# A change to a kernel

A Trainium2 kernel in raw Bass. Each change is traced through the code before it is run; then its result is given, and at the end why.

## The inputs

The reference program's inputs, by name, type and shape:

~~~text
x: float32 [32, 128, 128]
cond_1024: float32 [32, 128]
ctx_1024: float32 [32, 77, 128]
L0_xcond_W_mod: float32 [128, 768]
L0_xcond_b_mod: float32 [768]
L0_xcond_W_qkv: float32 [128, 384]
L0_xcond_b_qkv: float32 [384]
L0_xcond_W_proj: float32 [128, 128]
L0_xcond_b_proj: float32 [128]
L0_xcond_W_qc: float32 [128, 128]
L0_xcond_b_qc: float32 [128]
L0_xcond_W_kvc: float32 [128, 256]
L0_xcond_b_kvc: float32 [256]
L0_xcond_W_cproj: float32 [128, 128]
L0_xcond_b_cproj: float32 [128]
L0_xcond_W_mlp1: float32 [128, 512]
L0_xcond_b_mlp1: float32 [512]
L0_xcond_W_mlp2: float32 [512, 128]
L0_xcond_b_mlp2: float32 [128]
~~~

## The kernel

This version passes the check below. Parts that the changes do not touch are left out, as marked.

~~~python
from contextlib import ExitStack
import concourse.bass as bass
from concourse import mybir
B, T, C = 32, 128, 128
H, D = 16, 8
S = 77
F = 512
G = 2
NPAIR = B // G
GT, GS = G * T, G * S
NF = F // 128
MG = 4
# ... lines 13 to 24 left out
NM = H // 2
def self_max(t):
    return ("here", t) if t < NU else None
def cross_max(t):
    return ("back2", t - NU) if t >= NU else None
def cross_exp(t):
    return ("back3", t - 1) if 1 <= t <= NU else None
def self_exp(t):
    return ("here", t - NU - 1) if t > NU else ("back1", NU - 1) if t == 0 else None
def cross_pv(t):
    return ("back3", t - 2) if 2 <= t <= NU + 1 else None
def self_pv(t):
    return ("here", t - NU - 2) if t > NU + 1 else ("back1", NU - 2 + t) if t <= 1 else None
def ring(*streams):
    return [(n, *f(t)) for t in range(BEATS) for n, f in streams if f(t)]
# ... lines 40 to 52 stand in the diff
        self.i, self.k = i, k
        self.n = 2 * i + k
        self.par = k % 2
        self.turn = i + k // 2
    def exists(self):
        return not isinstance(self.n, int) or 0 <= self.n < NPAIR
    def first(self, m=1):
        return isinstance(self.n, int) and self.n < m
    def shift(self, d):
        return Pair(self.i, self.k + d)
class Slot:
    def __init__(self, i, k):
        here = Pair(i, k)
        self.pairs = {"far": here.shift(2), "ahead": here.shift(1), "here": here,
                      "back1": here.shift(-1), "back2": here.shift(-2), "back3": here.shift(-3),
                      "back4": here.shift(-4)}
        self.i, self.k = i, k
    def pair(self, whose):
        p = self.pairs[whose]
        return p if p.exists() else None
    def unit(self, use):
        return (self.pair(use[0]), use[1]) if use and self.pair(use[0]) else None
# ... lines 75 to 89 left out
    def job_before(self, name):
        names = [m[0] for m in MISC]
        slot, at = self, names.index(name)
        for _ in range(4 * len(MISC)):
# ... lines 94 to 97 left out
            if bank == BANK[name] and slot.pairs[whose].exists():
# ... lines 99 to 102 left out
def slots(engine, emit, between=None):
# ... lines 104 to 112 left out
def block_kernel(nc, x, cond, ctx, w_mod, b_mod, w_qkv, b_qkv, w_proj, b_proj, w_qc, b_qc, w_kvc, b_kvc,
# ... lines 114 to 117 left out
    with es:
        def sb(name, shape, dt=f32):
            return es.enter_context(nc.sbuf_tensor(name, shape, dt))
        def pairbuf(name, shape, dt=f32):
            return [sb(f"{name}{i}", shape, dt) for i in range(2)]
        sems = {}
# ... lines 124 to 127 left out
        ctx_sb = sb("ctx_sb", [S, B, C])
# ... lines 129 to 139 left out
        bdh = sb("bdh", [C, 4])
# ... lines 141 to 153 left out
        qk_st = pairbuf("qk_st", [128, NM, 2, GT], bf16)
        qkc_st = pairbuf("qkc_st", [128, NM, 2, GT], bf16)
# ... lines 156 to 158 left out
        for kind, rows in (("x", T), ("ctx", S), ("x1", T)):
            ln[kind] = dict(rows=rows, stats=sb(f"{kind}_stats", [rows, G, 6]), mv=sb(f"{kind}_mv", [rows, G, 2]),
                            ve=sb(f"{kind}_ve", [rows, G]), rstd=sb(f"{kind}_rstd", [rows, G]),
                            xn=sb(f"{kind}_n", [rows, G, C]))
        xmT = sb("xmT", [C, GT])
        cT = sb("cT", [C, GS])
        x1T = sb("x1T", [C, GT])
        qkp = sb("qkp", [C, 2, 3, GT], bf16)
        qkcp = sb("qkcp", [C, 2, 3, GT], bf16)
        qkr = sb("qkr", [C, 2, GT])
        qcx = sb("qcx", [C, GT])
        kcx = sb("kcx", [C, GS])
        qcr = sb("qcr", [C, GT])
        kcr = sb("kcr", [C, GS])
        mx = sb("mx", [T, G, H])
        mxc = sb("mxc", [T, G, H])
        nm = sb("nm", [T, G, 2, H], bf16)
        nmc = sb("nmc", [T, G, 2, H], bf16)
        nmT = sb("nmT", [2 * H, G, T], bf16)
# ... lines 178 to 185 left out
        oT = sb("oT", [C, GT])
        ocT = sb("ocT", [C, GT])
# ... lines 188 to 202 left out
        hT = [t[:].rearrange("p h a t -> p (h a t)").bitcast(f32)[:, 0:NF * MG * T].rearrange(
            "p (k t) -> p k t", k=NF) for t in qk_st]
# ... lines 205 to 209 left out
        ps_misc = [es.enter_context(nc.psum_tensor(f"ps_misc{i}", [128, 512], f32)) for i in range(3)]
        ps_nt, ps_y, ps_yt = ps_misc[2], ps_o, ps_misc[0]
        ps_h = [wide[k // 2][:, k % 2] for k in range(4)]
        for name in ("w_in wm_in wq_in bm_in bd_in b_in bc_in b1_in w12_in wc_in x_in0 x_in1 x_in2 x_in3 x_in4 c_in0 c_in1 c_in2 c_in3 c_in4 z_pool z_dve zq_set zk_set zv_set zvc_set "
                     "pad_set id_set wdh_set wdc_set cond_t condT_set "
                     "tanh_set sig_set silu_set mod_ps mod_set bo_ps bo_set gb_set gsrc_set g1_set gr_set g2_set g3_set g_ps g_set sel_set "
                     "xt_ps qk_ps v_ps ctxt_ps kvc_ps proj_ps x1t_ps qc_ps projc_ps mts_ps mtc_ps "
                     "smax_ps smaxc_ps st_ps stc_ps pv_ps pvc_ps ot_ps obt_ps oct_ps obct_ps "
                     "xmT_set qk0_set v_set cT_set kvc0_set x1T_set qc0_set exp_set expc_set "
                     "sum_set sumc_set oT_set ocT_set "
                     "qch_set kch_set gbc_ps gbc_set wg_set qkr_set kcr_set qcr_set mx_set mxc_set nmh_set nm_set nmch_set nmc_set nmT_set "
                     "nmcT_set rden_set o_set rdenc_set oc_set x1_set x2_set "
                     "qk1_set qk2_set kc1_set kc2_set qc1_set qc2_set "
# ... lines 223 to 228 left out
        for kind in ln:
            for what in ("stats", "mv", "ve", "rstd", "n"):
                sem(f"{kind}_{what}_set")
        def w(eng, name, value):
            eng.wait_ge(sems[name], value)
        def hold(eng, name, value):
            eng.wait_ge(sems[name], value)
            eng.sem_inc(sems[f"held_{eng.engine.name}"], 1)
        EMPTIED = {"max_c1": ("nmcT_set", lambda p: 2 * p.n + 2), "proj_c": ("x2_set", lambda p: p.n + 1),
                   "ctx_t": ("cT_set", lambda p: p.n + 1), "x_t": ("xmT_set", lambda p: p.n + 1),
                   "max_s0": ("nmT_set", lambda p: 2 * p.n + 1), "o_t": ("o_set", lambda p: p.n + 1),
                   "v": ("v_set", lambda p: p.n + 1), "ob_t": ("oT_set", lambda p: p.n + 1),
                   "qk": ("qkr_set", lambda p: p.n + 1), "max_s1": ("nmT_set", lambda p: 2 * p.n + 2),
                   "proj": ("x1_set", lambda p: p.n + 1), "kv_c": ("kvc0_set", lambda p: p.n + 1),
                   "max_c0": ("nmcT_set", lambda p: 2 * p.n + 1), "oc_t": ("oc_set", lambda p: p.n + 1),
                   "x1_t": ("x1T_set", lambda p: p.n + 1), "obc_t": ("ocT_set", lambda p: p.n + 1),
                   "q_c": ("qc0_set", lambda p: p.n + 1)}
# ... lines 246 to 253 left out
        key_parts = [qkcp[:, 1, n].rearrange("c (b k) -> c b k", b=G)[:, :, 0:S] for n in range(3)]
        u32 = mybir.dt.uint32
        block = es.enter_context(nc.Block())
        @block.sync
        def _(sp):
            def o_rows(src):
                return src.rearrange("(j r m) c -> r j m c", r=2, m=2 * D)
            def halves(n, src, at, name):
                for s_ in range(2):
                    sp.dma_start(bdh[HALF * s_:HALF * (s_ + 1), n:n + 1],
                                 src[at:at + C].rearrange("(m s d o) -> s d m o", s=2, d=D, o=1)[s_]
                                 ).then_inc(sems[name], 16)
            def load_x(n):
                lo, hi = PIECES[n:n + 2]
                sp.dma_start(xs[:, lo:hi], x[lo:hi].rearrange("b t c -> t b c")).then_inc(sems[f"x_in{n}"], 16)
            def load_c(n):
                lo, hi = PIECES[n:n + 2]
                sp.dma_start(ctx_sb[:, lo:hi], ctx[lo:hi].rearrange("b t c -> t b c")).then_inc(sems[f"c_in{n}"], 16)
            sp.dma_start(cond_sb[:], cond).then_inc(sems["wm_in"], 16)
            sp.dma_start(wmod_sb[:], w_mod).then_inc(sems["wm_in"], 16)
            load_x(0)
            sp.dma_start(wqkv_sb[:], w_qkv).then_inc(sems["wq_in"], 16)
            load_x(1)
            for r in range(2):
                sp.dma_start(wcproj_sb[r * C // 2:(r + 1) * C // 2], o_rows(w_cproj)[r]).then_inc(sems["w_in"], 16)
            for dst, src in ((wqc_sb, w_qc), (wkvc_sb, w_kvc)):
                sp.dma_start(dst[:], src).then_inc(sems["wc_in"], 16)
            load_c(0)
            def stack(dst, parts, name, last):
                for c, (a, b) in enumerate(COMBOS):
                    if max(a, b) == last:
                        sp.dma_start(dst[c:128:ROWSTEP], parts[:].rearrange("c a p t -> c (a p) t")[:, a:b + 4:b + 3 - a]
                                     ).then_inc(sems[name], 16)
            def max_rows(dst, b, src, name):
                for r in range(2):
                    sp.dma_start(dst[KROWS + r:128:HALF, :, 0, b * T:(b + 1) * T],
                                 src[r * H:(r + 1) * H, b]).then_inc(sems[name], 16)
            def slot(s):
                a, h, f, e = (s.pair(n) for n in ("ahead", "here", "back2", "back3"))
                if f:
                    if f.first(2):
                        w(sp, "zq_set", 4)
                        w(sp, "zk_set", 4)
                    hold(sp, "kc2_set", f.n + 1)
                    hold(sp, "qch_set", f.n + 1)
                    if not f.first(2):
                        w(sp, "stc_ps", 2 * NU * (f.n - 1))
                    stack(qkc_st[f.par], qkcp, f"qkc_in{f.par}", 0)
                if e:
                    w(sp, "nmcT_set", 2 * e.n + 2)
                    max_rows(qkc_st[e.par], 1, nmcT, f"mc_in{e.par}1")
                if f:
                    w(sp, "qc1_set", f.n + 1)
# ... lines 307 to 315 stand in the diff
                        w(sp, "zk_set", a.n + 1)
                    hold(sp, "qk0_set", a.n + 1)
                    if not a.first(2):
# ... lines 319 to 331 stand in the diff
            def between(s):
                if s == -1:
                    with nc.allow_non_contiguous_dma(reason="bias columns"):
                        halves(2, b_qc, 0, "bc_in")
                        halves(3, b_kvc, 0, "bc_in")
                    load_c(1)
                    load_x(2)
                if s == 0:
                    load_x(3)
                    load_c(2)
                if s == 1:
                    load_x(4)
                    load_c(3)
                    load_c(4)
                if s == 1:
                    with nc.allow_non_contiguous_dma(reason="bias columns"):
                        sp.dma_start(b1_sb[:], b_mlp1.rearrange("(k c) -> c k", k=NF)).then_inc(sems["b1_in"], 16)
                    sp.dma_start(w1_sb[:], w_mlp1).then_inc(sems["w12_in"], 16)
                    sp.dma_start(w2_sb[:], w_mlp2.rearrange("(k f) c -> f k c", k=NF)).then_inc(sems["w12_in"], 16)
            slots(sp, slot, between)
            def store(g, par):
                w(sp, "m_out_set", g + 1)
# ... lines 354 to 356 left out
                sp.dma_start(dst, src).then_inc(sems[f"out{par}"], 16)
            with sp.Fori(0, NGRP // 2) as i:
                store(2 * i, 0)
                store(2 * i + 1, 1)
            w(sp, "out0", 16 * (NGRP // 2))
            w(sp, "out1", 16 * (NGRP // 2))
        @block.gpsimd
        def _(pool):
# ... lines 365 to 373 left out
            for par in range(2):
                nc.gpsimd.memset(qk_st[par][:, :, 1].bitcast(u32), 0x3F803F80).then_inc(sems["zk_set"], 1)
# ... lines 376 to 383 left out
            for vt in vc_m:
                for s_ in range(2):
                    last = nc.gpsimd.memset(vt[0:S].rearrange("t b (m s) n -> t (b m) s n", s=2)[
                        :, :, s_, 2 * D * s_ + D:2 * D * s_ + D + 1], 1.0)
            last.then_inc(sems["zvc_set"], 1)
            def rstd(kind, p):
                L = ln[kind]
                w(pool, f"{kind}_mv_set", p.n + 1)
                nc.gpsimd.tensor_tensor(L["ve"][:], L["mv"][:, :, 1], eps_sb[0:L["rows"], 0:G],
                                        ALU.add).then_inc(sems[f"{kind}_ve_set"], 1)
                w(pool, f"{kind}_ve_set", p.n + 1)
                if not p.first():
                    w(pool, f"{kind}_n_set", p.n)
                nc.gpsimd.tensor_tensor(L["rstd"][:], L["ve"][:], mhalf[0:L["rows"], 0:G],
                                        ALU.pow).then_inc(sems[f"{kind}_rstd_set"], 1)
            def halves(p, rest, dst, name):
                nc.gpsimd.tensor_copy(dst[1], rest).then_inc(sems[f"{name}1_set"], 1)
                w(pool, f"{name}1_set", p.n + 1)
                nc.gpsimd.tensor_tensor(dst[2], rest, dst[1], ALU.subtract).then_inc(sems[f"{name}2_set"], 1)
            def parts(p, whole, dst, rest, ready, name, loaded):
# ... lines 404 to 408 left out
                hold(pool, ready, p.n + 1)
                nc.gpsimd.tensor_copy(dst[0], whole).then_inc(sems[f"{name}h_set"], 1)
                w(pool, f"{name}h_set", p.n + 1)
                nc.gpsimd.tensor_tensor(rest, whole, dst[0], ALU.subtract).then_inc(sems[f"{name}r_set"], 1)
                hold(pool, f"{name}r_set", p.n + 1)
                halves(p, rest, dst, name)
            def split_max(p, b, mxt, nmt, counted, high, both, taken):
                if not p.first():
                    w(pool, taken, 2 * p.n + b - 1)
                hold(pool, counted, NU * p.n + 2 * b + 2)
                nc.gpsimd.tensor_copy(nmt[:, b, 0], mxt[:, b]).then_inc(sems[high], 1)
                w(pool, high, 2 * p.n + b + 1)
                nc.gpsimd.tensor_tensor(nmt[:, b, 1], mxt[:, b], nmt[:, b, 0], ALU.subtract).then_inc(sems[both], 1)
# ... lines 422 to 425 left out
                nc.gpsimd.tensor_tensor(m_rstd[:], m_ve[:], mhalf[:, 0:MG], ALU.pow).then_inc(sems["m_rstd_set"], 1)
            def gated(p):
                if p.first():
                    w(pool, "gbc_set", 2 * NF)
                else:
                    w(pool, "proj_ps", p.n)
                nc.gpsimd.tensor_tensor(selp[:], sel[:, batches(p)], ones[:, 0:G], ALU.mult)
                nc.gpsimd.tensor_tensor(wg[:], wproj_sb[:].unsqueeze(1).to_broadcast([C, G, C]), gate_bc[:, batches(p)],
                                        ALU.mult).then_inc(sems["wg_set"], 1)
            def slot(s):
                far, a, h, d, f = (s.pair(n) for n in ("far", "ahead", "here", "back1", "back2"))
                if f:
# ... lines 438 to 462 stand in the diff
                if f:
                    split_max(f, 1, mxc, nmc, "mxc_set", "nmch_set", "nmc_set", "mtc_ps")
                if a and a.first():
                    pool.wait_ge(sems["wc_in"], 16 * 2)
                    for n, src in ((2, wqc_sb), (3, wkvc_sb)):
                        for s_ in range(2):
                            last = nc.gpsimd.tensor_copy(
                                wdh[:, n, HALF * s_:HALF * (s_ + 1)].rearrange("c (d m) -> c d m", d=D),
                                src[:, 0:C].rearrange("c (m s d) -> c s d m", s=2, d=D)[:, s_])
                        last.then_inc(sems["wdc_set"], 1)
                    for par in range(2):
                        nc.gpsimd.memset(qkc_st[par][:, :, 1].bitcast(u32), 0).then_inc(sems["z_pool"], 1)
                    nc.gpsimd.memset(qkcp[:].bitcast(u32), 0).then_inc(sems["pad_set"], 1)
                    pool.wait_ge(sems["z_pool"], 8)
                    for par in range(2):
                        nc.gpsimd.memset(qkc_st[par][:, :, 1].rearrange("c m (b k) -> c m b k", b=G)[:, :, :, 0:S],
# ... lines 479 to 483 left out
        def _(dve):
            for st in qk_st:
                nc.vector.memset(st[:, :, 0].bitcast(u32), 0).then_inc(sems["zq_set"], 1)
# ... lines 487 to 494 left out
            def tables(ks, n):
                dve.wait_ge(sems["mod_ps"], n)
                dve.wait_ge(sems["bm_in"], 16)
                for k in ks:
                    last = nc.vector.tensor_scalar(mod[:, k], ps_max[:, int(k < 2), k * B:(k + 1) * B], bmod_sb[:, k:k + 1],
                                                   1.0 if k in (1, 4) else 0.0, ALU.add, ALU.add)
                last.then_inc(sems["mod_set"], 1)
# ... lines 502 to 517 left out
                dve.wait_ge(sems["mod_set"], 2)
# ... lines 519 to 538 left out
            def stats(kind, p, src):
                L = ln[kind]
                for b in range(G):
                    last = nc.vector.bn_stats(L["stats"][:, b], src(b))
                last.then_inc(sems[f"{kind}_stats_set"], 1)
            def aggregate(kind, p):
                L = ln[kind]
                hold(dve, f"{kind}_stats_set", p.n + 1)
                for b in range(G):
                    last = nc.vector.bn_aggr(L["mv"][:, b], L["stats"][:, b])
                last.then_inc(sems[f"{kind}_mv_set"], 1)
            def normalise(kind, p, src, taken):
                L = ln[kind]
                w(dve, f"{kind}_rstd_set", p.n + 1)
                if not p.first():
                    w(dve, taken, p.n)
                for b in range(G):
                    last = nc.vector.tensor_scalar(L["xn"][:, b], src(b), L["mv"][:, b, 0:1], L["rstd"][:, b:b + 1],
                                                   ALU.subtract, ALU.mult)
                last.then_inc(sems[f"{kind}_n_set"], 1)
            def arrived(name, p, pieces):
                if isinstance(p.n, int) and p.n in pieces:
                    for n in pieces[p.n]:
                        dve.wait_ge(sems[f"{name}{n}"], 16)
            def x_of(p):
                return lambda b: xs[:, batch(p, b)].rearrange("t o c -> t (o c)")
            def ctx_of(p):
                return lambda b: ctx_sb[:, batch(p, b)].rearrange("t o c -> t (o c)")
# ... lines 567 to 574 left out
            def attention_out(p, kind, job, ready, rden_name, name, taken):
                src = ps_misc[BANK[job]][:].rearrange("q (r m x) -> q r m x", r=2 * G, x=2 * D)
# ... lines 577 to 584 left out
            def rest(psum, bias, part, dst):
                return nc.vector.scalar_tensor_tensor(dst, psum, bias, part, ALU.add, ALU.subtract)
            def residual(p, ready, job, name):
                w(dve, ready, p.n + 1)
                nc.vector.tensor_tensor(xs[:, batches(p)], xs[:, batches(p)],
                                        ps_misc[BANK[job]][:, 0:GT].rearrange("t (b c) -> t b c", b=G),
                                        ALU.add).then_inc(sems[name], 1)
# ... lines 592 to 596 left out
            def m_norm(g, par, first=False):
                if not first:
                    hold(dve, "m_n_set", g)
# ... lines 600 to 602 left out
                hold(dve, "m_stats_set", g + 1)
# ... lines 604 to 606 left out
                if not first and not (isinstance(g, int) and g < 2):
                    hold(dve, "m_nt_ps", g - 1)
# ... lines 609 to 615 left out
                if not first:
                    w(dve, f"out{par}", 16 * (g // 2) if isinstance(g, int) else 8 * (g - par))
                nc.vector.tensor_tensor(m_out[par][:], xs[:, group(g)],
                                        ps_yt[:, :].rearrange("t (b c) -> t b c", b=MG), ALU.add).then_inc(sems["m_out_set"], 1)
            def slot(s):
                far, a, h, d, f, e, z = (s.pair(n) for n in ("far", "ahead", "here", "back1", "back2", "back3", "back4"))
                for t in range(BEATS):
                    if t == 3 and s.last(2):
                        dve.wait_ge(sems["x2_set"], NPAIR - 3)
                        m_norm(0, 0, True)
                    if t == 0 and s.last(1):
                        m_norm(1, 1)
                    if t == 1 and z:
# ... lines 629 to 639 stand in the diff
                        attention_out(e, "c", "oc_t", "oct_ps", "rdenc_set", "oc_set", "obct_ps")
                    use = s.unit(self_max(t))
                    if use:
                        maxima(*use, "smax_ps", mx, T, "mx_set", "nm_set")
# ... lines 644 to 667 stand in the diff
                        if far.first():
# ... lines 669 to 674 stand in the diff
                    gate_rows()
            slots(dve, slot)
            dve.wait_ge(sems["x2_set"], NPAIR)
            m_norm(2, 0)
            m_residual(0, 0, True)
            m_norm(3, 1)
            m_residual(1, 1, True)
            with dve.Fori(1, NGRP // 2 - 1) as i:
                m_norm(2 * i + 2, 0)
                m_residual(2 * i, 0)
                m_norm(2 * i + 3, 1)
                m_residual(2 * i + 1, 1)
            m_residual(NGRP - 2, 0)
            m_residual(NGRP - 1, 1)
        @block.scalar
        def _(act):
            def o_rows(src):
                return src.rearrange("(j r m) c -> r j m c", r=2, m=2 * D)
            def halves(n, src, at, name):
                for s_ in range(2):
                    act.dma_start(bdh[HALF * s_:HALF * (s_ + 1), n:n + 1],
# ... lines 696 to 721 left out
            def empty_max(p, b, job, ready, dst, name, loaded):
                w(act, ready, 2 * p.n + b + 1)
                if not p.first():
                    q = p.shift(-1)
                    w(act, f"{loaded}{q.par}{b}", 16 * 2 * (q.turn + 1))
                nc.scalar.activation(dst[:, b], ps_misc[BANK[job]][:].bitcast(bf16)[0:2 * H, 0:T],
                                     ACT.Copy).then_inc(sems[name], 1)
# ... lines 729 to 734 left out
            def copy(dst, src, ready, p, name, taken):
                w(act, ready, p.n + 1)
                if not p.first():
                    w(act, taken, p.n)
                nc.scalar.activation(dst, src, ACT.Copy).then_inc(sems[name], 1)
# ... lines 740 to 764 left out
            def slot(s):
                a, h, d, f, e, z = (s.pair(n) for n in ("ahead", "here", "back1", "back2", "back3", "back4"))
                for t in range(BEATS):
                    if t == 6 and s.last(2):
                        m_modulate(0, 0, True)
                    if t == 3 and s.last(1):
                        m_modulate(1, 1)
                    if t == 5 and s.last(1):
                        m_gelu(0, 0, range(0, 2))
                    if t == 0 and z:
                        copy(ocT[:], ps_misc[BANK["obc_t"]][:, 0:GT], "obct_ps", z, "ocT_set", "projc_ps")
                    if t == 0 and f:
                        w(act, "qc_ps", f.n + 1)
                        if f.first():
                            act.wait_ge(sems["bc_in"], 16 * 4)
                        else:
                            w(act, "qcr_set", f.n)
                        nc.scalar.activation(qcx[:], ps_misc[BANK["q_c"]][:, 0:GT], ACT.Identity,
# ... lines 783 to 791 stand in the diff
                        else:
                            w(act, "v_ps", a.n)
                            w(act, "qk_ps", a.n)
                        for b in range(G):
                            last = nc.scalar.activation(xmT[:, b * T:(b + 1) * T],
# ... lines 797 to 807 stand in the diff
                            act.wait_ge(sems["bd_in"], 16 * 4)
                        else:
                            q = a.shift(-1)
                            w(act, f"qk_in{q.par}", 16 * NCMB * (q.turn + 1))
# ... lines 812 to 817 stand in the diff
                        w(act, "kvc_ps", d.n + 1)
                        src = ps_misc[BANK["kv_c"]]
                        if d.first():
                            act.wait_ge(sems["zvc_set"], 1)
                            act.wait_ge(sems["bc_in"], 16 * 4)
                        else:
                            w(act, "kcr_set", d.n)
                        nc.scalar.activation(kcx[:], src[:, 0:GS], ACT.Identity, bias=bdh[:, 3:4])
                        if not d.first(2):
                            w(act, "pvc_ps", NU * (d.n - 1))
                        values(vc_m[d.par], S, src[0:S, GS:GS + G * C]).then_inc(sems["kvc0_set"], 1)
                    if t == 7 and d:
                        w(act, "x1t_ps", d.n + 1)
                        nc.scalar.activation(x1T[:], ps_misc[BANK["x1_t"]][:, 0:GT], ACT.Copy).then_inc(sems["x1T_set"], 1)
                    if t == 7 and f:
                        empty_max(f, 0, "max_c0", "mtc_ps", nmcT, "nmcT_set", "mc_in")
                    use = s.unit(self_exp(t))
                    if use:
                        exps(*use, "st_ps", p_s, "exp_set", "pv_ps")
                    use = s.unit(cross_exp(t))
                    if use:
                        exps(*use, "stc_ps", p_c, "expc_set", "pvc_ps")
                    if t == 1 and d:
# ... lines 841 to 847 stand in the diff
                        if not a.first(2):
                            w(act, "pv_ps", NU * (a.n - 1))
                        values(v_m[a.par], T, ps_misc[BANK["v"]][:, 0:G * C]).then_inc(sems["v_set"], 1)
                    if t == 5 and e:
                        sums(e, "c", ps_o, "pvc_ps", "sumc_set", "oct_ps")
                if a and a.first():
                    for n in range(4):
                        spread(n, ps_st[:, n % 2])
                if s.last(1):
                    m_gelu(0, 0, range(2, NF))
            slots(act, slot)
            m_gate(0, 0)
# ... lines 860 to 873 left out
        def _(pe):
# ... lines 875 to 883 left out
            def bank(s, name):
# ... lines 885 to 889 left out
                return ps_misc[BANK[name]]
            def scores(p, u, st, keys, counted):
                b, r = divmod(u, 2)
                for j in range(4):
                    for s_ in range(2):
                        lo, m = HALF * s_, 2 * j + r
                        last = mm(ps_max[:, s_, j * T:j * T + keys], st[p.par][lo:lo + KROWS, m, 0, b * T:(b + 1) * T],
                                  st[p.par][lo:lo + KROWS, m, 1, b * T:b * T + keys], start=True, stop=True)
                        if j == 3:
                            last.then_inc(sems[counted], 1)
            def scores_t(p, u, st, counted):
                b, r = divmod(u, 2)
                for j in range(4):
                    for s_ in range(2):
                        lo, m = HALF * s_, 2 * j + r
                        last = mm(ps_st[:, s_, j * T:(j + 1) * T], st[p.par][lo:lo + HALF, m, 1, b * T:(b + 1) * T],
                                  st[p.par][lo:lo + HALF, m, 0, b * T:(b + 1) * T], start=True, stop=True)
# ... lines 907 to 938 left out
                last.then_inc(sems["m_nt_ps"], 1)
# ... lines 940 to 947 left out
                       stop=True).then_inc(sems["m_h_ps"], 1)
            def m_down(g, par, first=False):
                if not first:
                    w(pe, "m_y_set", g)
                for k in range(NF):
                    w(pe, "m_hT_set", NF * g + k + 1)
                    last = mm(ps_y[:, :], w2_sb[:, k], hT[par][:, k], start=(k == 0), stop=(k == NF - 1))
                last.then_inc(sems["m_y_ps"], 1)
            def m_back(g, par, first=False):
                w(pe, "m_y_set", g + 1)
                if not first:
                    w(pe, "m_out_set", g)
                for b in range(MG):
# ... lines 961 to 967 stand in the diff
                    dst = bank(s, job)
                    w(pe, f"{kind}_n_set", p.n + 1)
                    for b in range(G):
                        last = tr(dst[:, b * rows:(b + 1) * rows], ln[kind]["xn"][:, b], ident[0:rows, 0:rows])
                    last.then_inc(sems[counted], 1)
                def flip(job, p, srcs, ready, counted):
                    dst = bank(s, job)
                    w(pe, ready, p.n + 1)
                    for n, src in enumerate(srcs):
                        last = tr(dst[:, n * 128:(n + 1) * 128], src, ident[:])
                    last.then_inc(sems[counted], 1)
                def flip_sums(job, kind, p, ready, counted):
# ... lines 980 to 983 left out
                def project(job, p, weights, src, ready, counted, cols=GT):
# ... lines 985 to 992 left out
                for t in range(BEATS):
                    use = s.unit(self_max(t))
                    if use:
# ... lines 996 to 999 left out
                        scores(p, u, qk_st, T, "smax_ps")
                    use = s.unit(cross_max(t))
                    if use:
# ... lines 1003 to 1006 left out
                        scores(p, u, qkc_st, S, "smaxc_ps")
                    use = s.unit(self_exp(t))
                    if use:
# ... lines 1010 to 1013 left out
                        if u % 2 == 0:
                            w(pe, f"m_in{p.par}{u // 2}", 16 * 2 * (p.turn + 1))
                        scores_t(p, u, qk_st, "st_ps")
                    use = s.unit(cross_exp(t))
                    if use:
# ... lines 1019 to 1022 left out
                        scores_t(p, u, qkc_st, "stc_ps")
# ... lines 1024 to 1054 left out
                            m_up(0, 0, True, (t - 3,))
                        if t == 7:
                            m_up(1, 1, chunks=range(0, 2))
                    if t == 0 and e:
                        max_t("max_c1", e, 1, nmc, "nmc_set", "mtc_ps")
                    if t == 0 and z:
                        dst = bank(s, "proj_c")
                        w(pe, "ocT_set", z.n + 1)
                        for i in range(0, T, 32):
                            mm(dst[i:i + 32, 0:G * C], ones[:, i:i + 32], g_rows[:, 2].unsqueeze(1).to_broadcast([128, G, C]),
                               start=True, stop=False)
                        for b in range(G):
                            for i in range(0, T, 32):
# ... lines 1068 to 1077 stand in the diff
                        flip_sums("o_t", "s", d, "sum_set", "ot_ps")
                    def rows_v():
                        dst = bank(s, "v")
                        for b in range(G):
                            last = mm(dst[:, b * C:(b + 1) * C], xmT[:, b * T:(b + 1) * T], wqkv_sb[:, 2 * C:3 * C],
                                      start=True, stop=True)
                        last.then_inc(sems["v_ps"], 1)
                    def rows_qk():
                        dst = bank(s, "qk")
                        if a.first():
# ... lines 1088 to 1106 stand in the diff
                        dst = bank(s, "proj")
                        w(pe, "oT_set", d.n + 1)
                        w(pe, "wg_set", d.n + 1)
                        for b in range(G):
                            for i in range(0, T, 32):
                                mm(dst[i:i + 32, b * C:(b + 1) * C], selp[:, b:b + 1].to_broadcast([128, 32]), g_rows[:, 1],
                                   start=True, stop=False)
                            for i in range(0, T, 32):
                                last = mm(dst[i:i + 32, b * C:(b + 1) * C], oT[:, b * T + i:b * T + i + 32], wg[:, b],
                                          start=False, stop=True)
                        last.then_inc(sems["proj_ps"], 1)
                    if t == 5 and d:
                        dst = bank(s, "kv_c")
                        w(pe, "cT_set", d.n + 1)
                        if d.first():
                            pe.wait_ge(sems["wdc_set"], 2)
                        for i in range(0, C, 32):
                            mm(dst[i:i + 32, 0:GS], wdh[:, 3, i:i + 32], cT[:], start=True, stop=True)
                        for b in range(G):
                            for i in range(0, S, 32):
                                n = min(32, S - i)
                                last = mm(dst[i:i + n, GS + b * C:GS + (b + 1) * C], cT[:, b * S + i:b * S + i + n],
                                          wkvc_sb[:, C:2 * C], start=True, stop=True)
                        last.then_inc(sems["kvc_ps"], 1)
                    if t == 6 and f:
                        max_t("max_c0", f, 0, nmc, "nmc_set", "mtc_ps")
                    if t == 6 and e:
                        flip_sums("oc_t", "c", e, "sumc_set", "oct_ps")
                    if t == 6 and d:
                        transposed("x1_t", "x1", d, T, "x1t_ps")
                    if t == 7 and e:
# ... lines 1138 to 1143 stand in the diff
                    pe.wait_ge(sems["mod_set"], 2)
                    pe.wait_ge(sems["w_in"], 16 * 4)
                    pe.wait_ge(sems["b_in"], 16 * 7)
                    mm(ps_max[:, 1, 0:1], wproj_sb[:], bv_sb[:, 0:1], start=True, stop=True)
                    mm(ps_max[:, 1, 1:2], wcproj_sb[:], bv_sb[:, 1:2], start=True, stop=True).then_inc(sems["bo_ps"], 1)
                    pe.wait_ge(sems["g3_set"], 1)
                    rows = ps_max[:, 1].bitcast(bf16)
                    for n in range(2):
                        for i in range(3):
                            tr(rows[i * B:(i + 1) * B, (n + 1) * C:(n + 2) * C], g3[:, i, n * B:(n + 1) * B], ident16[:])
                    tr(rows[0:3, 3 * C:4 * C], g3[:, :, 2 * B], ident16[:]).then_inc(sems["g_ps"], 1)
                    for n in range(4):
                        spread(n, ps_st[:, n % 2])
# ... lines 1157 to 1195 left out
~~~

## The check

Each version is built for the chip and then run in the instruction-level simulator with its race detector on. The run must end, and the outputs must be finite and agree with the reference within bounds. A version can fail by a data race, a semaphore race, a deadlock, NaN or inf, wrong values, a read of memory that it has not written, or a refusal by the build. The simulator fills memory that was never written with NaN and refuses most reads of bytes that still belong to an earlier tile.

## Change 1, to the kernel above

~~~diff
--- before.py
+++ after.py
@@ -40,13 +40,13 @@
 MAX_RING = ring(("self", self_max), ("cross", cross_max))
 EXP_RING = ring(("self", self_exp), ("cross", cross_exp))
 MISC = [("max_c1", "back3", 0), ("proj_c", "back4", 1),
-        ("ctx_t", "back1", 2), ("x_t", "ahead", 0),
-        ("max_s0", "here", 1), ("o_t", "back1", 2), ("v", "ahead", 0),
-        ("ob_t", "back1", 1), ("qk", "ahead", 2),
-        ("max_s1", "here", 0), ("proj", "back1", 1),
-        ("kv_c", "back1", 2),
-        ("max_c0", "back2", 0), ("oc_t", "back3", 1), ("x1_t", "back1", 2),
-        ("obc_t", "back3", 0), ("q_c", "back1", 1)]
+        ("qk", "ahead", 0),
+        ("max_s0", "here", 2), ("o_t", "back1", 1),
+        ("ob_t", "back1", 2), ("ctx_t", "back1", 0), ("v", "ahead", 1),
+        ("max_s1", "here", 0), ("proj", "back1", 2),
+        ("kv_c", "back1", 1),
+        ("max_c0", "back2", 0), ("oc_t", "back3", 2), ("x1_t", "back1", 1),
+        ("obc_t", "back3", 0), ("q_c", "back1", 1), ("x_t", "far", 2)]
 BANK = {name: bank for name, _, bank in MISC}
 class Pair:
     def __init__(self, i, k):
@@ -307,9 +307,6 @@
                     stack(qkc_st[f.par], qkcp, f"qkc_in{f.par}", 1)
                     w(sp, "qc2_set", f.n + 1)
                     stack(qkc_st[f.par], qkcp, f"qkc_in{f.par}", 2)
-                if h:
-                    w(sp, "nmT_set", 2 * h.n + 1)
-                    max_rows(qk_st[h.par], 0, nmT, f"m_in{h.par}0")
                 if a:
                     if a.first(2):
                         w(sp, "zq_set", a.n + 1)
@@ -319,13 +316,16 @@
                         w(sp, "st_ps", 2 * NU * (a.n - 1))
                     stack(qk_st[a.par], qkp, f"qk_in{a.par}", 0)
                 if h:
-                    w(sp, "nmT_set", 2 * h.n + 2)
-                    max_rows(qk_st[h.par], 1, nmT, f"m_in{h.par}1")
+                    w(sp, "nmT_set", 2 * h.n + 1)
+                    max_rows(qk_st[h.par], 0, nmT, f"m_in{h.par}0")
                 if a:
                     w(sp, "qk1_set", a.n + 1)
                     stack(qk_st[a.par], qkp, f"qk_in{a.par}", 1)
                     w(sp, "qk2_set", a.n + 1)
                     stack(qk_st[a.par], qkp, f"qk_in{a.par}", 2)
+                if h:
+                    w(sp, "nmT_set", 2 * h.n + 2)
+                    max_rows(qk_st[h.par], 1, nmT, f"m_in{h.par}1")
                 if f:
                     w(sp, "nmcT_set", 2 * f.n + 1)
                     max_rows(qkc_st[f.par], 0, nmcT, f"mc_in{f.par}0")
@@ -438,25 +438,26 @@
                     parts(f, qcx[:], [qkcp[:, 0, n] for n in range(3)], qcr[:], "qc0_set", "qc", "qkc_in")
                 if s.last(2):
                     m_rstd_step(0)
+                if far:
+                    rstd("x", far)
                 if h:
                     split_max(h, 0, mx, nm, "mx_set", "nmh_set", "nm_set", "mts_ps")
-                    rstd("ctx", h)
                 if d:
                     gated(d)
-                if h:
-                    split_max(h, 1, mx, nm, "mx_set", "nmh_set", "nm_set", "mts_ps")
                 if a:
                     if not a.first():
                         q = a.shift(-1)
                         w(pool, f"qk_in{q.par}", 16 * NCMB * (q.turn + 1))
                     hold(pool, "qkr_set", a.n + 1)
                     halves(a, qkr[:], [qkp[:, :, n] for n in range(3)], "qk")
+                if h:
+                    split_max(h, 1, mx, nm, "mx_set", "nmh_set", "nm_set", "mts_ps")
                 if d:
                     rstd("x1", d)
                 if f:
                     split_max(f, 0, mxc, nmc, "mxc_set", "nmch_set", "nmc_set", "mtc_ps")
-                if far:
-                    rstd("x", far)
+                if h:
+                    rstd("ctx", h)
                 if d:
                     parts(d, kcx[:].rearrange("c (b k) -> c b k", b=G), key_parts,
                           kcr[:].rearrange("c (b k) -> c b k", b=G), "kvc0_set", "kc", "qkc_in")
@@ -629,11 +630,6 @@
                         residual(z, "projc_ps", "proj_c", "x2_set")
                     if t == 3 and d:
                         attention_out(d, "s", "o_t", "ot_ps", "rden_set", "o_set", "obt_ps")
-                    if t == 5 and d:
-                        residual(d, "proj_ps", "proj", "x1_set")
-                        hold(dve, "x1_set", d.n + 1)
-                        stats("x1", d, x_of(d))
-                        aggregate("x1", d)
                     if t == 6 and d:
                         normalise("x1", d, x_of(d), "x1t_ps")
                     if t == 7 and e:
@@ -644,24 +640,7 @@
                     use = s.unit(cross_max(t))
                     if use:
                         maxima(*use, "smaxc_ps", mxc, S, "mxc_set", "nmc_set")
-                    if t == 4 and a:
-                        w(dve, "qk0_set", a.n + 1)
-                        if not a.first():
-                            w(dve, "qk2_set", a.n)
-                        rest(ps_misc[BANK["qk"]][:, 0:GT], bdh[:, 0:1], qkp[:, 0, 0], qkr[:, 0])
-                        rest(ps_misc[BANK["qk"]][:, GT:2 * GT], bdh[:, 1:2], qkp[:, 1, 0],
-                             qkr[:, 1]).then_inc(sems["qkr_set"], 1)
-                    if t == 0 and a:
-                        normalise("x", a, x_of(a), "xt_ps")
-                        if a.first():
-                            tables(range(2, 6), 2)
-                            for st in qkc_st:
-                                nc.vector.memset(st[:, :, 0].bitcast(u32), 0).then_inc(sems["zq_set"], 1)
-                    if t == 2 and h:
-                        arrived("c_in", h, {0: (0,), 1: (1,), 3: (2, 3, 4)})
-                        stats("ctx", h, ctx_of(h))
-                        aggregate("ctx", h)
-                    if t == 1 and far:
+                    if t == 0 and far:
                         arrived("x_in", far, {0: (0,), 1: (1,), 4: (2,), 5: (3, 4)})
                         stats("x", far, x_of(far))
                         aggregate("x", far)
@@ -669,6 +648,28 @@
                             key_sums()
                             tables(range(2), 1)
                             head_columns()
+                    if t == 2 and a:
+                        w(dve, "qk0_set", a.n + 1)
+                        if not a.first():
+                            w(dve, "qk2_set", a.n)
+                        rest(ps_misc[BANK["qk"]][:, 0:GT], bdh[:, 0:1], qkp[:, 0, 0], qkr[:, 0])
+                        rest(ps_misc[BANK["qk"]][:, GT:2 * GT], bdh[:, 1:2], qkp[:, 1, 0],
+                             qkr[:, 1]).then_inc(sems["qkr_set"], 1)
+                    if t == 4 and d:
+                        residual(d, "proj_ps", "proj", "x1_set")
+                        hold(dve, "x1_set", d.n + 1)
+                        stats("x1", d, x_of(d))
+                        aggregate("x1", d)
+                    if t == 5 and h:
+                        arrived("c_in", h, {0: (0,), 1: (1,), 3: (2, 3, 4)})
+                        stats("ctx", h, ctx_of(h))
+                        aggregate("ctx", h)
+                    if t == 6 and far:
+                        normalise("x", far, x_of(far), "xt_ps")
+                        if far.first():
+                            tables(range(2, 6), 2)
+                            for st in qkc_st:
+                                nc.vector.memset(st[:, :, 0].bitcast(u32), 0).then_inc(sems["zq_set"], 1)
                     if t == 7 and h:
                         normalise("ctx", h, ctx_of(h), "ctxt_ps")
                 if a and a.first():
@@ -783,9 +784,7 @@
                                              bias=bdh[:, 2:3]).then_inc(sems["qc0_set"], 1)
                     if t == 1 and e:
                         empty_max(e, 1, "max_c1", "mtc_ps", nmcT, "nmcT_set", "mc_in")
-                    if t == 2 and d:
-                        copy(cT[:], ps_misc[BANK["ctx_t"]][:, 0:GS], "ctxt_ps", d, "cT_set", "kvc_ps")
-                    if t == 2 and a:
+                    if t == 1 and a:
                         w(act, "xt_ps", a.n + 1)
                         if a.first():
                             act.wait_ge(sems["mod_set"], 1)
@@ -797,11 +796,7 @@
                                                         ps_misc[BANK["x_t"]][:, b * T:(b + 1) * T], ACT.Identity,
                                                         bias=column(mod[:, 0], a, b), scale=column(mod[:, 1], a, b))
                         last.then_inc(sems["xmT_set"], 1)
-                    if t == 3 and h:
-                        empty_max(h, 0, "max_s0", "mts_ps", nmT, "nmT_set", "m_in")
-                    if t == 4 and d:
-                        copy(oT[:], ps_misc[BANK["ob_t"]][:, 0:GT], "obt_ps", d, "oT_set", "proj_ps")
-                    if t == 4 and a:
+                    if t == 2 and a:
                         w(act, "qk_ps", a.n + 1)
                         src = ps_misc[BANK["qk"]]
                         if a.first():
@@ -812,6 +807,12 @@
                         nc.scalar.activation(qkp[:, 0, 0], src[:, 0:GT], ACT.Identity, bias=bdh[:, 0:1])
                         nc.scalar.activation(qkp[:, 1, 0], src[:, GT:2 * GT], ACT.Identity,
                                              bias=bdh[:, 1:2]).then_inc(sems["qk0_set"], 1)
+                    if t == 3 and h:
+                        empty_max(h, 0, "max_s0", "mts_ps", nmT, "nmT_set", "m_in")
+                    if t == 4 and d:
+                        copy(oT[:], ps_misc[BANK["ob_t"]][:, 0:GT], "obt_ps", d, "oT_set", "proj_ps")
+                    if t == 4 and d:
+                        copy(cT[:], ps_misc[BANK["ctx_t"]][:, 0:GS], "ctxt_ps", d, "cT_set", "kvc_ps")
                     if t == 5 and h:
                         empty_max(h, 1, "max_s1", "mts_ps", nmT, "nmT_set", "m_in")
                     if t == 6 and d:
@@ -841,7 +842,7 @@
                         sums(d, "s", ps_o, "pv_ps", "sum_set", "ot_ps")
                     if t < 4 and h and h.first():
                         spread(4 + t, ps_st[:, t % 2])
-                    if t == 3 + (a.first() if a else 0) and a:
+                    if t == 4 and a:
                         w(act, "v_ps", a.n + 1)
                         if a.first():
                             act.wait_ge(sems["zv_set"], 1)
@@ -961,7 +962,7 @@
                     last = tr(ps_yt[:, b * C:(b + 1) * C], m_y[par][:, b * T:(b + 1) * T], ident[:])
                 last.then_inc(sems["m_yt_ps"], 1)
             def slot(s):
-                a, h, d, f, e, z = (s.pair(n) for n in ("ahead", "here", "back1", "back2", "back3", "back4"))
+                far, a, h, d, f, e, z = (s.pair(n) for n in ("far", "ahead", "here", "back1", "back2", "back3", "back4"))
                 max_read = {"self": "mx_set", "cross": "mxc_set"}
                 exp_read = {"self": "exp_set", "cross": "expc_set"}
                 def transposed(job, kind, p, rows, counted):
@@ -1068,10 +1069,6 @@
                                 last = mm(dst[i:i + 32, b * C:(b + 1) * C], ocT[:, b * T + i:b * T + i + 32], wcproj_sb[:],
                                           start=False, stop=(b == G - 1))
                         last.then_inc(sems["projc_ps"], 1)
-                    if t == 1 and d:
-                        transposed("ctx_t", "ctx", d, S, "ctxt_ps")
-                    if t == 1 and a:
-                        transposed("x_t", "x", a, T, "xt_ps")
                     if t == 2 and h:
                         max_t("max_s0", h, 0, nm, "nm_set", "mts_ps")
                     if t == 2 and d:
@@ -1088,19 +1085,14 @@
                             pe.wait_ge(sems["wdh_set"], 1)
                         mm(dst[:, 0:GT], wdh[:, 0], xmT[:], start=True, stop=True)
                         mm(dst[:, GT:2 * GT], wdh[:, 1], xmT[:], start=True, stop=True).then_inc(sems["qk_ps"], 1)
-                    if t == 2 and a:
+                    if t == 1 and a:
                         w(pe, "xmT_set", a.n + 1)
-                        if a.first():
-                            rows_qk()
-                        else:
-                            rows_v()
+                        rows_qk()
                     if t == 3 and d:
                         flip_out("ob_t", "s", d, "o_set", "obt_ps")
+                        transposed("ctx_t", "ctx", d, S, "ctxt_ps")
                     if t == 3 and a:
-                        if a.first():
-                            rows_v()
-                        else:
-                            rows_qk()
+                        rows_v()
                     if t == 4 and h:
                         max_t("max_s1", h, 1, nm, "nm_set", "mts_ps")
                     if t == 4 and d:
@@ -1138,6 +1130,8 @@
                         flip_out("obc_t", "c", e, "oc_set", "obct_ps")
                     if t == 7 and d:
                         project("q_c", d, wdh[:, 2], x1T[:], "x1T_set", "qc_ps")
+                    if t == 7 and far:
+                        transposed("x_t", "x", far, T, "xt_ps")
                     if h and h.first() and t < 4:
                         spread(4 + t, ps_st[:, t % 2])
                 if a and a.first():
~~~

### Trace

1. Hunks in order.
- MISC: new order and banks. Bank 0: max_c1, qk, ctx_t, max_s1, max_c0, obc_t. Bank 1: proj_c, o_t, v, kv_c, x1_t, q_c. Bank 2: max_s0, ob_t, proj, oc_t, x_t. `x_t` now serves "far".
- SP: `max_rows` b=0 goes after stack 0 of `a`, b=1 after stacks 1 and 2.
- Pool: `rstd("x", far)` earlier, `rstd("ctx", h)` later, `split_max(h, 1)` after `halves(a)`.
- DVE: x stats t0, qkr t2, x1 residual t4, ctx stats t5, x normalise t6 for `far`, with `tables(range(2, 6), 2)`.
- ACT: xmT t1, qk t2, cT t4 after oT, v always t4.
- PE: qk t1, ctx_t t3, v t3, x_t t7 for `far`.

2. Does PE issue match MISC, on which `job_before` walks? PE: t0 max_c1, proj_c; t1 qk; t2 max_s0, o_t; t3 ob_t, ctx_t, v; t4 max_s1, proj; t5 kv_c; t6 max_c0, oc_t, x1_t; t7 obc_t, q_c, x_t. This is the MISC sequence exactly.

3. Middle slot k=6: far=8, a=7, h=6, d=5, f=4, e=3, z=2. Is there a cycle?
- x_t of 7 ran at t7 of slot 5. ACT t1 waits `xt_ps` 8 and sets `xmT_set` 8; PE t1 qk waits that, and bank 0 waits `nmcT_set` 8, given by ACT t1 before xmT.
- ACT t2 sets `qk0_set` 8; DVE t2 sets `qkr_set` 8.
- max_s0 takes bank 2 after `xmT_set` 8 and waits `nm_set` 13. Pool gets there after x rstd of 8, whose stats are DVE t0, and after maxima u0 and u1 at t0 and t1.
- o_t waits `x2_set` 3 (DVE t1). DVE t3 sets `o_set` 6. ob_t waits `nmT_set` 13 (ACT t3). ctx_t waits `qkr_set` 8. v waits `o_set` 6.
- ACT t4 sets oT, cT, v. max_s1 waits `cT_set` 6 and `nm_set` 14; Pool needs `qkr_set` 8 and DVE t3 maxima first. All come earlier.
- proj t4, DVE t4 residual, Pool rstd x1, DVE t6 normalise, PE t6 x1_t. kv_c waits `v_set` 8; x1_t waits `kvc0_set` 6 (ACT t6).
- obc_t waits `nmcT_set` 9 (ACT t7); q_c waits `x1T_set` 6; x_t waits `oc_set` 4 (DVE t7).
No wait points to a later instruction that depends on it.

4. Pool's tail: could `rstd("ctx", h)` after `split_max(f, 0)` block? split_max needs cross maxima u0 and u1, DVE t4 and t5, and at t5 maxima precede the ctx stats in code. DVE t7 `normalise("ctx", ...)` then finds its rstd. Pool is not waiting on DVE t7 before that point.

5. SP: stack 0 of 7 waits `st_ps` 2*4*6 = 48, the last self exp of pair 5 being at t=0 of this slot. m_in b=0 for pair 6 then needs ACT t3 and is used by PE at t5; b=1 is used at t7 and follows `qk2_set` 8, which Pool gives after DVE t2. Ordered in time, and PE t1 to t4 needs none of them.

6. Buffers with moved reads. x xn: `w(dve, taken, p.n)` on `xt_ps` protects the transpose of the preceding pair. x rstd: Pool waits `x_n_set` p.n. x mv: rewritten at DVE t0 after the same engine's normalise, which waited for the rstd made from it. ctx xn: normalise of 6 waits `ctxt_ps` 6, so pair 5's transposes are finished. xmT: waits `v_ps` and `qk_ps` a.n. v_m of 7 waits `pv_ps` 24; pair 5's last pv is at t1.

7. Start, slot -2: only far=0. DVE stats, `tables(range(2), 1)`, then at t6 normalise and `tables(range(2, 6), 2)`, which now waits for `mod_ps` 2 one slot earlier. `x_n_set` 1 is posted before that wait, so PE's x_t is not held up by it. The PE lines producing `mod_ps` are left out; no cycle shows in print. ACT at slot -1 needs only `mod_set` 1. In slot -1, x_t of 1 waits `xmT_set` 1, set at ACT t1.

8. End. Pair 15 is z at k=19, so the tail's last slot is taken as 19 and `s.last(2)` as 17 (`last` itself is left out). There f=15, e=14, z=13, and jobs max_c1, proj_c, max_c0, oc_t, obc_t remain. The MLP begins there: DVE t3 `m_norm(0, 0, True)`, ACT t6 `m_modulate(0, 0, True)`. `ps_nt` is still `ps_misc[2]`.

9. Which jobs share bank 2 in slot 17? Before: ctx_t, o_t, qk, kv_c, x1_t, all for pairs that no longer exist there; the bank was free. After: oc_t of pair 14, written by PE at t6 and read by DVE at t7 in `attention_out(e, "c", "oc_t", ...)`. So `ps_nt` and oc_t now share a physical bank in the same slot.

10. oc_t's bank wait comes from MISC: the nearest earlier bank-2 user is oc_t of pair 13, `oc_set` 14. Its data wait is `sumc_set`, from ACT t5, which precedes `m_modulate` at t6 on ACT. Neither covers ACT's read of `ps_nt`. MISC does not know the MLP job.

11. Both placements of the `ps_nt` transposes in slot 17, their call being in left-out lines. If before oc_t on PE: oc_t may overwrite the bank while ACT modulates from it, PE not having waited for that read. If after oc_t: they overwrite it while DVE t7 has not read; their input comes from `m_norm`, DVE t3, so it does not imply that read. The Trainium skill's PSUM page says two engines on one bank and quadrant at once collide and must be guarded by bank. Only a call in slot 19, or an unseen extra wait, would order it (obc_t waits `oc_set` 15 first). ACT's t6 position argues for a call in slot 17.

12. Slot 18: `m_norm(1, 1)` at DVE t0 follows the t7 read of slot 17's oc_t, so the later use of bank 2 by its transposes is ordered behind that read. `ps_yt` in bank 0 shows no printed use inside the slots.

13. Weighing: the steady state and start close by printed waits. The tail has `ps_nt` on bank 2, into which oc_t was moved without a matching wait. A PSUM race between PE and ACT (or DVE) is the likely first failure; wrong values would only follow it. Doubt remains because the call to the transposes is unseen.

Verdict before the run: it fails with a data race (chance of passing: 27 in 100).

### Result

The version failed with a data race.

~~~text
PsumBankConflict: PSUM bank conflict (core 0): Activation READ(ps_misc2) and the earlier PE WRITE(ps_misc2) both use PSUM bank 7, partitions 0-31, and nothing orders them: the earlier instruction is PE instruction #4059 and engine Activation is only synchronized with PE instructions through #4046.
Prior Instruction I-5966 :  PE Matmult out=[dt.float32@ps_misc2_set+384:[[512, 128], [1, 128]]] in=[dt.float32@ident_set:[[128, 128], [1, 128]], dt.float32@c_sum_set+384:[[512, 128], [1, 128]]] start_tensor_calc=True stop_tensor_calc=True is_transpose=True tile_size=(128, 128) tile_position=(0, 0)  update:S[oct_ps]++1
Current Instruction I-2974 : ACT Activation wait:S[m_nt_ps]>=1 out=[dt.float32@m_nT0_set:[[512, 128], [1, 128]]] in=[dt.float32@ps_misc2_set:[[512, 128], [1, 128]], dt.float32@mod_set+96:[[192, 128], [1, 1]], dt.float32@mod_set+128:[[192, 128], [1, 1]], 0] func=ActivationFunctionType.Identity 
~~~

## Trying a fix

Steps 9 to 11 found it: oc_t of pair 14 shares `ps_misc2` with `ps_nt`. PE #4059 is the flip ending in `oct_ps`; Activation, after `m_nt_ps`>=1, is ordered only through #4046. The repair takes oc_t off that bank: exchanging it with x1_t leaves bank 2 idle in the tail.

~~~diff
--- before.py
+++ after.py
@@ -46,5 +46,5 @@
         ("max_s1", "here", 0), ("proj", "back1", 2),
         ("kv_c", "back1", 1),
-        ("max_c0", "back2", 0), ("oc_t", "back3", 2), ("x1_t", "back1", 1),
+        ("max_c0", "back2", 0), ("oc_t", "back3", 1), ("x1_t", "back1", 2),
         ("obc_t", "back3", 0), ("q_c", "back1", 1), ("x_t", "far", 2)]
 BANK = {name: bank for name, _, bank in MISC}
~~~

In slot 17 no bank 2 job has a pair left, so `ps_nt` has the bank alone. In the steady state oc_t waits `kvc0_set`, which ACT gives at t6 after kv_c. q_c waits `oc_set`, already needed by obc_t, and x_t waits `x1T_set`, already needed by q_c. No cycle appears. The remaining risk is a second fault at the start or in left-out lines that the first one hid. Chance of passing: 80 in 100.

The patched version passed the check.

The run confirms that the exchange of banks removes the conflict and that the rest of change 1 passes with it; the patched version was not run on a chip. The patch cures the fault by keeping `oc_t` out of `ps_nt`'s bank. It gives up only that bank choice: in the steady state `oc_t` now follows `kvc0_set`. The claims about bank waits rest partly on left-out lines of `job_before` and `bank`.

## Why change 1 failed

A job's bank wait comes from `MISC`, which does not list the MLP's use of `ps_nt`; that rule decides the case. Before the change `oc_t` stood in bank 1, and the jobs in bank 2 had no pair left in slot 17, so the bank was free there. The change put `oc_t` of pair 14 in bank 2, behind the MLP's transposes on PE and with no wait for ACT's read of them.

The Trainium skill's PSUM page asks for ordering by bank and quadrant. Where accesses overlap on a chip, `PSUM_COLLISION` is raised and colliding reads mostly get wrong data. A write landing first likely replaces the transposes.

The trace in hindsight. The trace's verdict was right. Steps 9 to 11 decided it. The result settles step 11's open placement: the transposes come before `oc_t`, and the pair is PE against ACT, not DVE.

Step 7's "needs only `mod_set` 1" holds for `mod_set` alone and is false as a list of waits: ACT in that slot also waits for `xt_ps`, `qk_ps`, `bd_in` 16 * 4, `zv_set`, `v_ps` and `gbc_ps`. It does not touch the verdict.

Step 11's "Only a call in slot 19, or an unseen extra wait" is too narrow. A call after `obc_t` at t7 of slot 17 would also follow DVE's read of `oc_t`, because `obc_t` waits for `oc_set` 15. The run shows that the call was not there.

Steps 8, 10 and 11 rested partly on left-out lines (`last`, the transposes' call, `job_before`). Step 12's ordering of later bank 2 use is shown only against DVE's `oc_t` read, not against ACT's.

To carry over. When a change reassigns PSUM banks in a job table, list every user of each bank that the table does not contain, such as the aliased `ps_nt`, and check, in every slot where both can be live (here in the tail), that waits, or queue order behind such waits, put each one's first write after the other's last read.
